# A change to a kernel

A Trainium2 kernel in raw Bass. Each change is traced through the code before it is run; then its result is given, and at the end why.

## The inputs

From the reference program:

~~~python
kernel_name = 'mk_xattn_ffn_d2_seqx_r4_5add20'
~~~

The reference program's inputs, by name, type and shape:

~~~text
x: float32 [4, 512, 256]
ctx_1024: float32 [4, 512, 256]
L0_xattn_W_diff: float32 [256, 256]
L0_xattn_b_diff: float32 [256]
L0_xattn_ln_g: float32 [256]
L0_xattn_ln_b: float32 [256]
L0_xattn_W1: float32 [1024, 256]
L0_xattn_b1: float32 [1024]
L0_xattn_W2: float32 [256, 1024]
L0_xattn_b2: float32 [256]
L0_ffn_W_in: float32 [256, 256]
L0_ffn_b_in: float32 [256]
L0_ffn_W_gate: float32 [256, 8]
L0_ffn_b_gate: float32 [8]
L0_ffn_W1: float32 [8, 256, 1024]
L0_ffn_b1: float32 [8, 1024]
L0_ffn_W2: float32 [8, 1024, 256]
L0_ffn_b2: float32 [8, 256]
L0_ffn_W_out: float32 [256, 256]
L0_ffn_b_out: float32 [256]
L1_xattn_Wq: float32 [256, 256]
L1_xattn_bq: float32 [256]
L1_xattn_Wk: float32 [256, 256]
L1_xattn_bk: float32 [256]
L1_xattn_Wv: float32 [256, 256]
L1_xattn_bv: float32 [256]
L1_xattn_Wo: float32 [256, 256]
L1_xattn_bo: float32 [256]
L1_ffn_w_red: float32 [256, 16]
L1_ffn_wg: float32 [8, 16]
L1_ffn_W1: float32 [8, 256, 512]
L1_ffn_b1: float32 [8, 512]
L1_ffn_W2: float32 [8, 512, 256]
L1_ffn_b2: float32 [8, 256]
~~~

## The kernel

This version passes the check below. Parts that the changes do not touch are left out, as marked.

~~~python
import numpy as np
import concourse.bass as bass
from concourse import mybir
from contextlib import ExitStack
from itertools import islice
F32 = mybir.dt.float32
F32R = mybir.dt.float32r
F16 = mybir.dt.float16
I32 = mybir.dt.int32
U32 = mybir.dt.uint32
ALU = mybir.AluOpType
ACT = mybir.ActivationFunctionType
AX = mybir.AxisListType
NB, TB, P, D = 4, 4, 128, 256
NT = NB * TB
S = 512
# ... lines 17 to 22 left out
NH, HD = 16, 16
# ... lines 24 to 31 left out
    def wait_ge(self, sem, value):
        if value > self.seen.get(sem.name, 0):
            self.eng.wait_ge(sem, value)
            self.seen[sem.name] = value
class Steps:
    def __init__(self, sem):
        self.sem, self.n, self.last = sem, {}, None
# ... lines 39 to 42 left out
class Bank:
    def __init__(self, ap, full, out, use):
        self.ap, self.full, self.out = ap, full, out
        self.mm, self.ev, self.before = (full, use), (out, use), (out, use - 1)
class Ring:
# ... lines 48 to 56 left out
    def rest(self, w):
        assert self.at == self.total, (self.at, self.total)
        for i, (_, _, out) in enumerate(self.banks):
# ... lines 60 to 66 left out
def beside(main, *sides, drain=True):
    due = [0.0] * len(sides)
    for _ in main:
        for i, (side, rate) in enumerate(sides):
# ... lines 71 to 95 left out
def build(nc, a, out):
    ctx = ExitStack()
    with ctx:
        sems = {}
        def sem(name):
            if name not in sems:
                sems[name] = ctx.enter_context(nc.semaphore("s_" + name))
            return sems[name]
# ... lines 104 to 141 left out
        DT = [MZ(f"DT{i}", 128, 2, S) for i in range(2)]
        LT = [MZ(f"LT{i}", 128, 2, S) for i in range(2)]
        ET = [MZ(f"ET{i}", 128, 4, S) for i in range(2)]
# ... lines 145 to 150 left out
        HT = [MZ(f"HT{i}", 128, 2, 2, S, dt=F16) for i in range(2)]
        gt_at = MZ.at
        G32 = [MZ(f"G32_{i}", 128, S) for i in range(2)]
        GT = [MZ(f"GT{i}", 128, 2, S, dt=F16) for i in range(8)]
        FZ = Zone(nc, MZ.at, MZ.end - MZ.at)
        gz = Zone(nc, gt_at, 40 * K)
        KVC = [gz(f"KVC{i}", 128, 2, S) for i in range(2)]
        KHL = [gz(f"KHL{i}", 128, 2, S, dt=F32R) for i in range(2)]
        VAB = gz("VAB", 128, 4, NH, 32)
# ... lines 160 to 163 left out
        SR = [FZ(f"SR{i}", 128, CH) for i in range(2)] + [nc.alloc_sbuf_tensor_at(f"SRs{i}", [128, CH], F32, offset=o) for i, o in enumerate(stage)]
# ... lines 165 to 170 left out
        class Experts:
            def __init__(self, L, starts, hc, n, func, b1, b2, te, rings):
# ... lines 173 to 183 left out
                self.buf = nc.dram_tensor(f"buf{L}", (n * TOK, 2 * D), F16, kind="Internal").ap()
                self.obuf = nc.dram_tensor(f"obuf{L}", (n * TOK, D), F32, kind="Internal").ap()
# ... lines 186 to 206 left out
                self.pf = zone(f"pf{L}", 128, ns, NT)
        R0 = Routing(0, 2, N0, rz0, tei0, pi0)
        GB = [nc.alloc_sbuf_tensor_at(f"GB{i}", [128, 2, D], F32, offset=MZ.start + (32 + 2 * i if i < 8 else 96 + 2 * i) * K) for i in range(NT)]
        cz = Split2(Zone(nc, WA.start, 18 * K), Zone(nc, SZ.start, 16 * K))
        MO = [cz(f"MO{i}", 128, 4, D) for i in range(2)]
        MT = [cz(f"MT{i}", 128, 2, S) for i in range(2)]
        AT = Zone(nc, MZ.start, 128 * K)
        QS = [AT(f"QS{i}", 128, 8, S, dt=F32R) for i in range(3)]
        KS = [AT(f"KS{i}", 128, 8, S, dt=F32R) for i in range(2)]
        VA = [AT(f"VA{i}", 128, 4, NH, 32) for i in range(2)]
        EZ = Split2(Zone(nc, WA.start, 18 * K), Zone(nc, SZ.start, 16 * K))
        EX = [EZ(f"EX{i}", 128, 2, S) for i in range(8)]
        LZ = Zone(nc, bin_off, K)
        ln3 = [stats(LZ, "a0", 4), stats(LZ, "a1", 12)]
        shift = [LZ("shift0", 128, 4), LZ("shift1", 128, 12)]
        MT_off, QHL_off, CX_off = WA.start + 18 * K, AT.at, AT.at + 4 * K
        QHL = [AT("QHL0", 128, 2, S, dt=F32R)]
        CX = AT("CX", 128, 4, D)
        QHL.append(nc.alloc_sbuf_tensor_at("QHL1", [128, 2, S], F32R, offset=AT.at))
        XQ = AT("XQ", 128, 4, D)
        XTR = AT("XTR", 128, 2, S)
        last_zone = AT.at
        MTR = nc.alloc_sbuf_tensor_at("MTR", [128, S], F32R, offset=MT_off)
        AZ = Zone(nc, SZ.start + 16 * K, 3 * K)
        MXB = [AZ(f"MX{i}", 128, 4, NH) for i in range(2)]
# ... lines 232 to 237 stand in the diff
        lgz1, top1, idxu1 = BZ("lgz1", 128, NT, E), BZ("top1", 128, NT, 8), BZ("idxu1", 128, NT, 8)
        scr, pi1 = BZ("scr", 128, NT), BZ("pi1", 128, 1, NT)
        tei1 = [BZ(f"tei1_{i}", 1, N1) for i in range(3)]
        exz = BZ("exz", 128, NT, E)
        lng1 = [stats(BZ, f"g{i}", 4) for i in range(2)]
        rz1 = Zone(nc, CX_off, 4 * K)
        R1 = Routing(1, 1, N1, rz1, tei1, pi1)
        HL1 = nc.alloc_sbuf_tensor_at("HL1", [128, NT, 2 * D], F16, offset=MZ.start + 16 * K)
        VA_off = MZ.start + 80 * K
        SR1 = [nc.alloc_sbuf_tensor_at(f"SR1_{i}", [128, CH], F32, offset=VA_off + 4 * K * i) for i in range(2)]
        SR2 = [nc.alloc_sbuf_tensor_at(f"SR2_{i}", [128, CH], F32, offset=VA_off + 4 * K * i) for i in range(4)]
        XT1 = nc.alloc_sbuf_tensor_at("XT1", [128, 2, S], F32, offset=QHL_off)
        XR1 = nc.alloc_sbuf_tensor_at("XR1", [16, S], F32, offset=MT_off)
        EZ1 = Split2(Zone(nc, WA.start, 18 * K), Zone(nc, SZ.start, 16 * K))
        b2m1 = EZ1("b2m1", 128, E * D)
        E1 = Experts(1, [MZ.start + 32 * K, MZ.start + 48 * K, MZ.start + 64 * K, last_zone], 4, N1, ACT.Gelu, b1m1, b2m1, tei1, EZ1)
        GB1 = [nc.alloc_sbuf_tensor_at(f"GB1_{i}", [128, D], F32, offset=MZ.start + i * K) for i in range(NT)]
        PB = [ctx.enter_context(nc.psum_tensor(f"pb{i}", [128, 1024], F32)) for i in range(4)]
        bank_ap = {i: PB[i // 2][:, i % 2 * 512:i % 2 * 512 + 512] for i in range(8)}
        bank_ap |= {"p0": PB[0][:, :], "p2": PB[1][:, :]}
        xv = a["x"].rearrange("b (t p) d -> b p t d", p=128)
        cv = a["ctx_1024"].rearrange("b (t p) d -> b p t d", p=128)
        ov = out.rearrange("b (t p) d -> p (b t) d", p=128)
        ring_of, uses = {}, {}
        for name, ids, total in (
                ("T", [0, 1], 14 * NB), ("S", [2, 3, 4], 14 * NB), ("Y", [5, 6, 7], 21 * NB + 2),
                ("eX0", [0, 1], N0), ("eU0", [2, 3, 4], 4 * N0), ("eD0", [5, 6, 7], SUB * N0), ("cT", [4, 5], 2 * NB), ("cY", [6, 7], 4 * NB),
                ("M", ["p0", "p2"], (32 + 2 + 4 + 3 + 4) * NB + 7 * (NB - 1) + 1), ("S2", [4, 5, 6], 64 * NB), ("o", [7], 4 * NB), ("R", [4, 5, 6, 7], 7 + 2),
                ("eX1", [0, 1], N1), ("eU1", [2, 3, 4], 2 * N1), ("eD1", [5, 6, 7], SUB * N1)):
            ring_of[name] = ids, [uses.get(BANK[i], 0) for i in ids], total
            for k, i in enumerate(ids):
                uses[BANK[i]] = uses.get(BANK[i], 0) + (total + len(ids) - 1 - k) // len(ids)
        def ring(name):
            return Ring(bank_ap, sem, *ring_of[name])
        def cut(hi, lo, src):
            return [(src[:, c:c + CH], hi[:, c:c + CH], lo[:, c:c + CH]) for c in range(0, hi.shape[1], CH)]
        splits = dict(a=(cut(*W1x, a["W1T"].rearrange("p c n -> p (c n)")) + cut(*W2x, a["W2T"].rearrange("p c n -> p (c n)")), SR0),
                      m=(cut(E0.w1h, E0.w1l, a["w1m0"]), SR), p=(cut(E0.w2h, E0.w2l, a["w2m0"]), SRW),
                      n=(cut(E1.w1h, E1.w1l, a["w1m1"]), SR1), o=(cut(E1.w2h, E1.w2l, a["w2m1"]), SR2))
        chunk_dma, chunk_at, slot_of, loaded_chunks, split_chunks = {}, {}, {}, {}, 0
        for tag in "ampno":
            chunks, bufs = splits[tag]
            chunk_at[tag] = split_chunks
            for i in range(len(chunks)):
                slot = slot_of[tag, i] = ("p" if tag == "p" else "w") + str(i % len(bufs))
                loaded_chunks[slot] = loaded_chunks.get(slot, 0) + 16
                chunk_dma[tag, i] = (sem("d_" + slot), loaded_chunks[slot])
            split_chunks += len(chunks)
        def hi_token(tag, i):
            return sem("w_hi"), chunk_at[tag] + i + 1
        def lo_token(tag, i=-1):
            return sem("w_lo"), chunk_at[tag] + (i if i >= 0 else len(splits[tag][0]) - 1) + 1
# ... lines 290 to 296 stand in the diff
        def nop(*_):
            return iter(())
        def skip_split(tag):
            yield from pause(1 + 2 * len(splits[tag][0]))
        def order(p):
            p["start"]()
            kvs = chain(*[p["kv"](b) for b in range(NB)])
            h0 = chain(p["pre"](0), p["s_exp"](0))
            p["kv_load"](0)
            next(h0)
            p["kv_load"](1)
            p["loads1"]()
            sp0 = p["split"]("a")
            next(sp0)
            p["loads2"]()
            beside(h0, (kvs, 1.0), drain=False)
            for b in range(NB):
                weave(chain(p["pre"](b + 1), p["s_exp"](b + 1)) if b + 1 < NB else None, p["rest"](b),
                      p["mlp"](b - 1) if b else kvs, None if b else sp0, p["moe_pre"](b - 2) if b >= 2 else None)
                if b == 0:
                    p["kv_done"]()
                if b == 2:
                    p["zero_rows"]()
            p["stage1_done"]()
            sp1 = p["split"]("m")
# ... lines 322 to 368 left out
        def sync_program(sync):
            w = Waits(sync)
            n = {}
            bO, M, S2, s2 = ring("o"), ring("M"), ring("S2"), []
            def load(name, o, i):
                n[name] = n.get(name, 0) + 16
                return sync.dma_start(o, i).then_inc(sem("d_" + name), 16)
            def start():
# ... lines 377 to 380 left out
                for i, name in enumerate(["L0_xattn_ln_g", "L0_xattn_ln_b", "L0_xattn_b_diff", "L0_xattn_b2", "L0_ffn_b_out",
# ... lines 382 to 441 left out
            def experts(M, deep):
# ... lines 443 to 445 left out
                ob_ = M.obuf.rearrange("(j s p) d -> j p s d", p=128, s=SUB)
                w.wait_ge(sem(f"d_sc{L}"), 16 * (2 - L) * NT)
                def fetch(j):
                    if j < M.n:
                        if j >= 2:
                            w.wait_ge(*eX.take().ev)
                        load(f"ex{j % 2}", M.xr[j % 2][:, :, :], bv_[j])
                def store(j):
                    for s in range(SUB):
                        w.wait_ge(*eD.take().ev)
                    load(f"eo{j % 2}", ob_[j], M.ob[j % 2][:, :, :])
                fetch(0)
                fetch(1)
                for j in range(M.n):
                    fetch(j + 2)
                    if deep and j:
                        store(j - 1)
                    if not deep:
                        store(j)
                if deep:
                    store(M.n - 1)
            def qprep(b):
                yield from pause(5)
                for c in range(2):
                    M.take()
# ... lines 471 to 485 stand in the diff
                for c in range(2):
                    w.wait_ge(sem(f"d_kw{c}"), 16 * (b + 1))
                if b >= 2:
                    for k in s2[64 * (b - 2) + 32 * half + 29:64 * (b - 2) + 32 * half + 32]:
                        w.wait_ge(*k.ev)
                sv = kd[b].rearrange("q (j r b) c n -> j q r (b c) n", j=2, r=16)
                for j in range(2):
                    for g, x in enumerate((0, 1, 0)):
                        r0 = 64 * j + 16 * g
                        load(f"ks{b % 2}{half}", KS[b % 2][r0:r0 + 16, sl, :].bitcast(F32), sv[j, x][:, sl])
            def load_v(b):
                w.wait_ge(sem("d_vw"), 16 * (b + 1))
                if b >= 2:
                    w.wait_ge(bO.banks[0][2], bO.base[0] + 4 * (b - 1))
                load(f"va{b % 2}", VA[b % 2][:, :, :, :], vd[b])
                yield
            def clear(i):
                w.wait_ge(sem("rows"), 1)
                for j in range(2):
                    load(f"one{i}", KS[i][64 * j + 48:64 * j + 49, :, :].bitcast(F32),
                         MTR[64:65, :].bitcast(F32).unsqueeze(1).to_broadcast([1, 8, S]))
                load_half(i, 0)
                load_half(i, 1)
                weave(load_v(i))
            def maxima(b, ahead=None):
                for half in range(2):
                    for t in range(4):
                        if ahead is not None and (half, t) == (1, 3):
                            load_half(ahead, 0)
                        for _ in range(4):
                            M.skip(1)
# ... lines 517 to 525 stand in the diff
                load("we", b1m1[:, :], a["b1m1"])
                load("we", wred[:, :, :], a["wred"])
                load("we", wg8[:, :], a["L1_ffn_wg"])
            def attend(b, tails):
                def tail():
                    yield from pause(4)
                    M.skip(1)
                    yield from pause(GAP + 1)
                    for c in range(2):
                        M.take()
                        yield from pause(GAP)
                    for t in range(4):
                        M.take()
                        yield from pause(2)
                for n in range(32):
                    s2.extend([S2.take(), S2.take()])
                    yield
                    if n in (12, 20, 28):
                        M.skip(1)
                    yield
                tails[b] = tail() if b < NB - 1 else pause(24)
            def gate(b):
                yield from pause(GAP)
                for n in (GAP, GAP, GAP + 1):
                    M.skip(1)
                    yield from pause(n)
# ... lines 552 to 568 left out
        def tensor_program(pe):
            w = Waits(pe)
            T, Sx, Y, psum_m = ring("T"), ring("S"), ring("Y"), ring("M")
            o, cT, cY, S2, R = ring("o"), ring("cT"), ring("cY"), ring("S2"), ring("R")
            et, lt = {}, {}
            def transpose4(r, tiles):
                k = r.take()
                w.wait_ge(*k.before)
                for i, t in enumerate(tiles):
# ... lines 578 to 591 left out
            def s_exp(b):
                w.wait_ge(*lt[b].ev)
# ... lines 594 to 601 left out
            def rest(b):
                w.wait_ge(*et[b].ev)
# ... lines 604 to 606 left out
                for t in range(4):
# ... lines 608 to 613 left out
                    if t % 2 == 1:
                        yield
                        for tt in (t - 1, t):
                            kt = T.take()
                            w.wait_ge(*kt.before)
                            w.wait_ge(*us[tt].ev)
# ... lines 620 to 624 left out
                            w.wait_ge(*kt.ev)
# ... lines 626 to 634 left out
            def mlp(b):
# ... lines 636 to 638 left out
                for hc in range(8):
# ... lines 640 to 642 left out
                    for n, (wt, i, c) in enumerate(seq):
# ... lines 644 to 648 left out
                for t in range(4):
                    k = Y.take()
                    w.wait_ge(*k.before)
                    for hc in range(8):
                        w.wait_ge(sem("g_lo"), 8 * b + hc + 1)
                        for n, (i, x) in enumerate(((0, 0), (0, 1), (1, 0))):
# ... lines 655 to 659 left out
            def project(r, src, wi, c):
                k = r.take()
                w.wait_ge(*k.before)
                for kk in range(2):
                    ins = pe.matmul(k.ap[:, 0:S], Wqkv[:, wi, kk, c * 128:(c + 1) * 128], src[:, kk, :], start=kk == 0, stop=kk == 1)
# ... lines 665 to 678 left out
            def moe_pre(b):
# ... lines 680 to 686 left out
                w.wait_ge(*kx.ev)
# ... lines 688 to 695 left out
                w.wait_ge(*kh.ev)
# ... lines 697 to 699 left out
                w.wait_ge(*kx.ev)
# ... lines 701 to 720 left out
            def experts(M, deep):
# ... lines 722 to 726 left out
                def load(j):
                    k = eX.take()
                    w.wait_ge(*k.before)
                    w.wait_ge(sem("idh"), 1)
                    w.wait_ge(*tile_dma("x", L, j))
                    kh = k.ap.bitcast(F16).rearrange("p (c n) -> p c n", c=4)
                    for s in range(SUB):
                        for c in range(4):
                            ins = pe.transpose(kh[:, c, s * 128:(s + 1) * 128], M.xr[j % 2][:, s, c * 128:(c + 1) * 128], identh[:, :])
                    ins.then_inc(k.full, 1)
                    return k
                def up(j, kx):
# ... lines 739 to 742 left out
                    w.wait_ge(*kx.ev)
                    for g in range(hc_n // 2):
                        k = eU.take()
                        w.wait_ge(*k.before)
                        for h2 in range(2):
                            hc = 2 * g + h2
                            seq = [(M.w1h, c, c) for c in range(2)] + [(M.w1h, c, 2 + c) for c in range(2)] + [(M.w1l, c, c) for c in range(2)]
                            for i, (wt, c, xc) in enumerate(seq):
# ... lines 751 to 784 left out
            def combine(b):
# ... lines 786 to 790 left out
                w.wait_ge(*k.ev)
# ... lines 792 to 799 left out
            def qprep(b):
# ... lines 801 to 806 left out
                w.wait_ge(*k.ev)
# ... lines 808 to 810 left out
            def maxima(b, ahead=None):
                for half in range(2):
                    w.wait_ge(*q_loaded(b))
                    w.wait_ge(sem(f"d_ks{b % 2}{half}"), 96 * (b // 2 + 1))
                    for t in range(4):
                        for s in range(4 * half, 4 * half + 4):
                            k = psum_m.take()
                            w.wait_ge(*k.before)
                            for j in range(2):
                                ins = pe.matmul(k.ap[:, j * S:(j + 1) * S], QS[b % 3][64 * j:64 * j + 48, s, t * 128:(t + 1) * 128],
# ... lines 821 to 824 left out
                    w.wait_ge(*k.ev)
                    transpose4(psum_m, [MXB[b % 2][:, t, 8 * half:8 * half + 8] for t in range(4)])
                    yield
            def attend(b, tails):
                box = {}
                def av(q):
                    g, kc = divmod(q, 4)
                    if kc == 0:
                        box["o"] = o.take()
                        w.wait_ge(*box["o"].before)
                        w.wait_ge(sem(f"d_va{b % 2}"), 16 * (b // 2 + 1))
                    m = 32 * b + 2 * q
                    for k in exps[2 * m:2 * m + 4]:
                        w.wait_ge(*k.ev)
                    for i in range(4):
                        ins = pe.matmul(box["o"].ap[32 * i:32 * i + 32, :], VA[b % 2][:, kc, 4 * g + i, :], EX[(m + i // 2) % len(EX)][:, i % 2, :],
                                        start=kc == 0, stop=kc == 3)
                    ins.then_inc(box["o"].full if kc == 3 else sem("av"), 1)
                    if kc == 3:
                        box[g] = box["o"]
                def norm(g, r):
                    w.wait_ge(*box[g].ev)
                    k = r.take()
                    w.wait_ge(*k.before)
                    for t in range(4):
                        ins = pe.transpose(k.ap[:, t * 128:(t + 1) * 128], OS[g % 2][:, t * 128:(t + 1) * 128], ident[:, :])
                    ins.then_inc(k.full, 1)
                    return k
# ... lines 853 to 859 stand in the diff
                        pe.matmul(k.ap, KS[b % 2][64 * j:64 * j + 49, s, kc * 128:(kc + 1) * 128], QS[b % 3][64 * j:64 * j + 49, s, :],
                                  start=True, stop=True).then_inc(k.full, 1)
                        exps.append(k)
                    yield
                    if n in (12, 20, 28):
                        norm((n - 12) // 8, psum_m)
                    if n % 2 and n >= 3:
                        av((n - 3) // 2)
                    yield
                if b == NB - 1:
                    S2.rest(w)
                def tail():
                    r = R if b == NB - 1 else psum_m
                    av(15)
                    yield
                    yield from pause(3)
                    k = norm(3, r)
                    yield from pause(GAP + 1)
                    w.wait_ge(*k.ev)
                    cx = CX[:, :, :].rearrange("p a n -> p (a n)").rearrange("p (t d) -> p t d", t=4)
                    ks = []
                    for c in range(2):
                        ks.append(transpose4(r, [cx[:, t, c * 128:(c + 1) * 128] for t in range(4)]))
                        yield from pause(GAP)
                    for t in range(4):
                        k = r.take()
                        w.wait_ge(*k.before)
                        for c in range(2):
                            w.wait_ge(*ks[c].ev)
# ... lines 889 to 898 left out
            def gate(b):
# ... lines 900 to 904 left out
                w.wait_ge(*kx.ev)
                k = psum_m.take()
                w.wait_ge(*k.before)
                for c in range(2):
                    ins = pe.matmul(k.ap[0:16, 0:S], wred[:, c, :], XT1[:, c, :], start=c == 0, stop=c == 1)
# ... lines 910 to 912 left out
                w.wait_ge(*k.ev)
# ... lines 914 to 925 left out
        def scalar_program(act):
            w = Waits(act)
            T, Sx, Y, psum_m = ring("T"), ring("S"), ring("Y"), ring("M")
            o, cT, S2, R = ring("o"), ring("cT"), ring("S2"), ring("R")
            def bank(x):
                return x[:, 0:S]
# ... lines 932 to 1002 left out
            def split(tag):
# ... lines 1004 to 1013 left out
                for i, (_, hi, _) in enumerate(chunks):
# ... lines 1015 to 1018 left out
            def moe_pre(b):
# ... lines 1020 to 1028 left out
                w.wait_ge(*kh.ev)
# ... lines 1030 to 1048 left out
                    reg = act.value_load(M.te[1][0:1, j:j + 1].bitcast(I32), min_val=0, max_val=(E - 1) * hc_n)
                    for g in range(hc_n // 2):
                        x = j * (hc_n // 2) + g
                        k = eU.take()
                        w.wait_ge(*k.mm)
                        w.wait_ge(sem(f"mid{L}"), max(x - 1, 0))
                        for h2 in range(2):
                            ins = act.activation(M.m32[x % 2][:, h2, :], k.ap[:, h2 * TOK:(h2 + 1) * TOK], M.func,
                                                 bias=M.b1[:, bass.ds(reg + 2 * g + h2, 1)], scale=1.0 / WS)
                        ins.then_inc(k.out, 1)
                    eD.skip(SUB)
                if L == 0:
                    eD.rest(w)
            def combine(b):
                yield
                for t in range(4):
                    tt = 4 * b + t
                    w.wait_ge(sem(f"d_g{b}"), 8 * 16)
                    w.wait_ge(sem("ww"), 1)
                    act.activation(MO[b % 2][:, t, :], GB[tt][:, 0, :], ACT.Copy, scale=ww[:, 0, tt:tt + 1]).then_inc(sem("mo_a"), 1)
                    if t % 2:
                        yield
                for c in range(2):
                    read_out(cT, MT[b % 2][:, c, :])
                yield
# ... lines 1074 to 1081 stand in the diff
                    ins = act.activation(XQ[:, t, :], X[:, 4 * b + t, :], ACT.Identity, scale=nt[:, at + t:at + t + 1], bias=sh[:, at + t:at + t + 1])
                ins.then_inc(sem("xq"), 1)
                yield from pause(5)
                for c in range(2):
                    read_out(psum_m, XTR[:, c, :], view=bank)
                    yield from pause(GAP)
# ... lines 1088 to 1093 stand in the diff
                for half in range(2):
                    for _ in range(16):
                        psum_m.skip(1)
                        yield
                        yield
                    psum_m.skip(1)
                    yield
            def attend(b, tails):
                for n in range(32):
                    m = 32 * b + n
                    if m >= len(EX):
                        w.wait_ge(*av_token(m - len(EX)))
                    for i in range(2):
                        k = S2.take()
                        w.wait_ge(*k.mm)
                        act.activation(EX[m % len(EX)][:, i, :], k.ap, ACT.Exp, scale=0.25).then_inc(k.out, 1)
                    yield
                    if n in (10, 18, 26):
                        read_out(o, OS[(n - 10) // 8 % 2][:, :])
                    if n in (12, 20, 28):
                        psum_m.skip(1)
                    yield
                def tail():
                    r = R if b == NB - 1 else psum_m
                    yield
                    read_out(o, OS[1][:, :])
                    yield from pause(3)
                    r.skip(1)
                    yield from pause(GAP + 1)
                    for c in range(2):
                        if c and b == NB - 1:
                            r.skip(1)
                        else:
                            read_out(r, XTR[:, c, :], view=bank)
                        yield from pause(GAP)
                    for t in range(4):
                        r.skip(1)
                        yield from pause(2)
# ... lines 1132 to 1139 stand in the diff
                k = psum_m.take()
                w.wait_ge(sem("xg"), b + 1)
                act.activation(HL1[:, 4 * b:4 * b + 4, 0:D], XQ[:, :, :], ACT.Copy).then_inc(sem("x_hi1"), 1)
                yield
                w.wait_ge(*k.mm)
                act.activation(XR1[:, :], k.ap[0:16, 0:S], ACT.Copy).then_inc(k.out, 1)
                yield from pause(GAP)
                psum_m.skip(1)
                yield
                yield from pause(GAP)
            order(dict(start=nop, kv_load=nop, loads1=nop, loads2=nop, pre=pre, s_exp=s_exp, rest=rest, mlp=mlp, kv=kv, split=split,
                       moe_pre=moe_pre, kv_done=nop, zero_rows=nop, stage1_done=nop, mlp_done=nop, route=route, route_done=nop, experts=experts,
                       combine_begin=nop, combine=combine, clear=nop, norms=nop, qprep=qprep, load_half=nop,
                       load_v=lambda b: pause(1), maxima=maxima, attend_loads=nop, attend=attend, wg_norm=lambda: psum_m.skip(1), gate=gate,
                       attend_done=nop, finish=nop))
        def vector_program(v):
            w, c = Waits(v), Steps(sem)
            T, Sx, Y, psum_m = ring("T"), ring("S"), ring("Y"), ring("M")
            cY, R = ring("cY"), ring("R")
            def rsqrt(x, n, tmp, parts=128):
                y, i1, t1, hv = (tmp[0:parts, k * n:(k + 1) * n] for k in range(4))
                w.wait_ge(*c.last)
                v.tensor_single_scalar(i1.bitcast(I32), x.bitcast(I32), 1, ALU.logical_shift_right).then_inc(*c.up("v"))
                v.tensor_scalar(hv, x, -0.5, None, ALU.mult, ALU.bypass)
                w.wait_ge(*c.last)
# ... lines 1165 to 1172 left out
            def ln_stats(tiles, of, ready=None):
                st, mv, ve, tmp = of
                for i, t in enumerate(tiles):
# ... lines 1176 to 1233 left out
            def rest(b):
                i, q, z = b % 2, Q[b % 3], UZ
                w.wait_ge(sem("qb"), b + 1)
                for t in range(4):
# ... lines 1238 to 1243 left out
                    if t % 2 == 1:
                        yield
                        for tt in (t - 1, t):
# ... lines 1247 to 1250 left out
                            f_done[tt] = ky.ev
# ... lines 1252 to 1258 left out
                for cc in range(2):
                    k = T.take()
                    w.wait_ge(*k.mm)
                    v.tensor_scalar(z[:, :, cc * 128:(cc + 1) * 128], k.ap.rearrange("p (t n) -> p t n", t=4), pp[:, cc:cc + 1], pp[:, 2 + cc:3 + cc],
                                    ALU.mult, ALU.add).then_inc(k.out, 1)
                w.wait_ge(*k.ev)
                zc = z[:, :, :].rearrange("p t (c n) -> p c t n", c=2)
                hi = HT[b % 2][:, 0, :, :].rearrange("p c (t n) -> p c t n", t=4)
                for cc in range(2):
                    ins = v.tensor_copy(hi[:, cc], zc[:, cc])
                ins.then_inc(*c.up("h_hi"))
                yield
            def mlp(b):
                q = Q[b % 3]
                if b == 0:
                    for cc in range(2):
                        w.wait_ge(sem(f"d_kw{cc}"), 16 * NB)
                    w.wait_ge(sem("d_vw"), 16 * NB)
                for hc in range(8):
                    k = Sx.take()
                    w.wait_ge(*k.ev)
# ... lines 1280 to 1283 left out
                for t in range(4):
# ... lines 1285 to 1287 left out
                    o.append(k.ev)
# ... lines 1289 to 1299 left out
            def kv(b):
                for cc in range(2):
                    k = Sx.take()
                    w.wait_ge(sem("k_hi"), 2 * b + cc + 1)
                    w.wait_ge(sem(f"d_kw{cc}"), 16 * b)
                    v.scalar_tensor_tensor(out=KHL[cc][:, 1, :], in0=k.ap, scalar=pp[:, 14 + cc:15 + cc], in1=KHL[cc][:, 0, :].bitcast(F32),
# ... lines 1306 to 1314 left out
            def split(tag):
# ... lines 1316 to 1319 left out
                for i, (_, hi, lo) in enumerate(chunks):
# ... lines 1321 to 1324 left out
            def moe_pre(b):
# ... lines 1326 to 1346 left out
                w.wait_ge(*k.ev)
# ... lines 1348 to 1357 left out
            def route(r):
# ... lines 1359 to 1393 left out
                w.wait_ge(*k2.ev)
                cur = r.tot
                for i, sh in enumerate((1, 2, 4, 8)):
# ... lines 1397 to 1407 left out
                for i, sh in enumerate((1, 2, 4)):
# ... lines 1409 to 1420 left out
                for i, f in enumerate((2 * hc * 128, hc, D)):
# ... lines 1422 to 1427 left out
                w.wait_ge(*k1.ev)
# ... lines 1429 to 1438 left out
            def experts(M, deep):
# ... lines 1440 to 1444 left out
                def load(j):
                    k = eX.take()
                    w.wait_ge(*k.mm)
                    v.tensor_copy(M.xt[j % 2][:, :, :], k.ap.bitcast(F16).rearrange("p (c n) -> p c n", c=4)).then_inc(k.out, 1)
                def up(j):
                    for g in range(hc_n // 2):
# ... lines 1451 to 1453 left out
                        w.wait_ge(*k.ev)
# ... lines 1455 to 1477 left out
            def combine_begin():
                for j in (N0 - 2, N0 - 1):
                    w.wait_ge(*tile_dma("o", 0, j))
                v.memset(MTR[64:65, :].bitcast(F32), 1.0).then_inc(*c.up("rows"))
            def combine(b):
# ... lines 1483 to 1487 left out
                                           op0=ALU.mult, op1=ALU.add).then_inc(*c.up("mo"))
                    if t % 2:
                        yield
                yield
                w.wait_ge(sem("xo"), b + 1)
                for t in range(4):
                    k = cY.take()
                    w.wait_ge(*k.mm)
                    v.tensor_tensor(X[:, 4 * b + t, :], k.ap[:, 0:D], X[:, 4 * b + t, :], ALU.add).then_inc(k.out, 1)
                    x2_done[4 * b + t] = k.ev
                    if t % 2:
                        yield
            x2_done, x3_done = {}, {}
            def norms(bs):
                ts = [4 * b + t for b in bs for t in range(4)]
                of, sh = ln3[bs[0] > 0], shift[bs[0] > 0]
                sc = ln_stats([X[:, t, :] for t in ts], of, [x2_done[t] for t in ts])
                for i, (m, r) in enumerate(sc):
                    ins = v.scalar_tensor_tensor(out=sh[:, i:i + 1], in0=m, scalar=-1.0, in1=r, op0=ALU.mult, op1=ALU.mult)
                ins.then_inc(*c.up("ln3"))
            def qprep(b):
                yield from pause(5)
                for cc in range(2):
                    psum_m.take()
                    yield from pause(GAP)
# ... lines 1513 to 1520 stand in the diff
            def maxima(b, ahead=None):
                mx = MXB[b % 2]
                for half in range(2):
                    for t in range(4):
                        for s in range(4 * half, 4 * half + 4):
                            k = psum_m.take()
                            w.wait_ge(*k.mm)
                            v.tensor_reduce(mx[:, t, 2 * s:2 * s + 2], k.ap.rearrange("p (j n) -> p j n", j=2), AX.X, ALU.max).then_inc(k.out, 1)
                            yield
# ... lines 1530 to 1536 stand in the diff
                cxv = CX[:, :, :].rearrange("p a n -> p (a n)").rearrange("p (t h d) -> p t h d", t=4, h=NH)
                def norm(g, r):
                    k, rc = r.take(), RC[g % 2]
                    w.wait_ge(*k.mm)
                    kv_ = k.ap[:, 0:S].rearrange("p (t j x) -> p t j x", t=4, j=4)
                    v.reciprocal(rc[:, :, :, 0], kv_[:, :, :, 16]).then_inc(*c.up("v"))
                    w.wait_ge(*c.last)
                    v.tensor_tensor(cxv[:, :, 4 * g:4 * g + 4, :], kv_[:, :, :, 0:16], rc[:, :, :, :].to_broadcast([128, 4, 4, 16]),
                                    ALU.mult).then_inc(k.out, 1)
                for n in range(32):
                    yield
                    if n in (12, 20, 28):
                        norm((n - 12) // 8, psum_m)
                    yield
                def tail():
                    r = R if b == NB - 1 else psum_m
                    yield
                    yield from pause(3)
                    norm(3, r)
                    yield from pause(GAP + 1)
                    for cc in range(2):
                        k = r.take()
                        if cc and b == NB - 1:
                            w.wait_ge(*k.mm)
                            v.tensor_copy(XTR[:, cc, :], k.ap).then_inc(k.out, 1)
                        yield from pause(GAP)
                    w.wait_ge(sem("xbo"), b + 1)
                    for t in range(4):
                        k = r.take()
                        w.wait_ge(*k.mm)
                        v.tensor_tensor(X[:, 4 * b + t, :], k.ap[:, 0:D], X[:, 4 * b + t, :], ALU.add).then_inc(k.out, 1)
                        x3_done[4 * b + t] = k.ev
                        yield from pause(2)
                tails[b] = tail()
            def wg_norm():
                w.wait_ge(sem("d_we"), 3 * 16)
                v.tensor_tensor(wgt[:, 0:16], wg8[:, :], wg8[:, :], ALU.mult).then_inc(*c.up("v"))
                w.wait_ge(*c.last)
                v.tensor_reduce(wgt[:, 16:17], wgt[:, 0:16], AX.X, ALU.add).then_inc(*c.up("v"))
                rsqrt(wgt[:, 16:17], 1, wgt[:, 20:24], parts=E)
                w.wait_ge(*c.last)
                v.tensor_tensor(wgt[:, 17:18], wgt[:, 16:17], wgt[:, 20:21], ALU.mult).then_inc(*c.up("v"))
                w.wait_ge(*c.last)
                v.tensor_scalar(wgt[:, 17:18], wgt[:, 17:18], 1e-4, None, ALU.max, ALU.bypass).then_inc(*c.up("v"))
                w.wait_ge(*c.last)
                v.reciprocal(wgt[:, 18:19], wgt[:, 17:18]).then_inc(*c.up("v"))
                w.wait_ge(*c.last)
                v.tensor_scalar(wgt[:, 32:48], wg8[:, :], wgt[:, 18:19], None, ALU.mult, ALU.bypass).then_inc(*c.up("wgn"))
                k = psum_m.take()
                w.wait_ge(*k.mm)
# ... lines 1587 to 1593 stand in the diff
                ins.then_inc(*c.up("xg"))
                yield from pause(GAP)
                for cc in range(2):
                    psum_m.take()
                    yield from pause(GAP)
                psum_m.take()
                yield
                yield from pause(GAP)
                k = psum_m.take()
                yield
                w.wait_ge(*k.mm)
                v.tensor_copy(lgz1[:, 4 * b:4 * b + 4, :], k.ap[:, 0:4 * E].rearrange("p (t e) -> p t e", e=E)).then_inc(k.out, 1)
                w.wait_ge(*k.ev)
                for t in range(4 * b, 4 * b + 4):
                    ins = v.max(top1[:, t, :], lgz1[:, t, :])
                ins.then_inc(*c.up("v"))
                w.wait_ge(*c.last)
                for t in range(4 * b, 4 * b + 4):
                    ins = v.max_index(idxu1[:, t, :].bitcast(U32), top1[:, t, :], lgz1[:, t, :])
                ins.then_inc(*c.up("top1"))
                yield from pause(GAP)
            def finish():
                for t in range(NT):
                    w.wait_ge(sem(f"d_g{t // 4}"), (8 + 4) * 16)
                    ins = v.scalar_tensor_tensor(out=X[:, t, :], in0=GB1[t][:, :], scalar=scr[:, t:t + 1], in1=X[:, t, :], op0=ALU.mult, op1=ALU.add)
# ... lines 1619 to 1625 left out
        def pool_program(pool):
            w = Waits(pool)
            Sx, Y = ring("S"), ring("Y")
# ... lines 1629 to 1671 left out
            def kv(b):
                for c in range(2):
                    k = Sx.take()
                    w.wait_ge(*k.ev)
# ... lines 1676 to 1681 left out
                w.wait_ge(*k.ev)
# ... lines 1683 to 1698 left out
                w.wait_ge(sem(f"x_lo{L}"), NB)
                rows, buf = (HL, E0.buf) if L == 0 else (HL1, E1.buf)
                for t in range(NT):
                    for s in range(r.ns):
                        pool.indirect_dma_start(out=buf, out_offset=bass.IndirectOffsetOnAxis(ap=r.pi[:, s, t:t + 1].bitcast(U32), axis=0),
                                                in_=rows[:, t, :], in_offset=None).then_inc(sem(f"d_sc{L}"), 16)
                if L == 0:
                    for b in range(NB):
                        x = X[:, 4 * b:4 * b + 4, :]
                        pool.tensor_tensor(x, x, bout.unsqueeze(1).to_broadcast([128, 4, D]), ALU.add).then_inc(sem("xo"), 1)
            def gather(obuf, pi, s, t, dst):
                pool.indirect_dma_start(out=dst, out_offset=None, in_=obuf,
                                        in_offset=bass.IndirectOffsetOnAxis(ap=pi[:, s, t:t + 1].bitcast(U32), axis=0)).then_inc(sem(f"d_g{t // 4}"), 16)
            def combine(b):
                for j in (N0 - 2, N0 - 1):
                    w.wait_ge(*tile_dma("o", 0, j))
                for t in range(4 * b, 4 * b + 4):
                    for s in range(2):
                        gather(E0.obuf, pi0, s, t, GB[t][:, s, :])
                yield
                yield from pause(5)
            def qprep(b):
                yield from pause(5 + 2 * GAP)
                x = X[:, 4 * b:4 * b + 4, :]
                w.wait_ge(sem("xq"), b + 1)
# ... lines 1724 to 1729 stand in the diff
            def gate(b):
                yield from pause(3 * GAP)
                w.wait_ge(sem("x_hi1"), b + 1)
                hs = HL1[:, 4 * b:4 * b + 4, :]
                pool.tensor_tensor(hs[:, :, D:2 * D], XQ[:, :, :], hs[:, :, 0:D], ALU.subtract).then_inc(sem("x_lo1"), 1)
                yield from pause(2 * GAP + 2)
            def finish():
                for j in (N1 - 2, N1 - 1):
                    w.wait_ge(*tile_dma("o", 1, j))
                for t in range(NT):
                    gather(E1.obuf, pi1, 0, t, GB1[t][:, :])
            order(dict(start=nop, kv_load=nop, loads1=nop, loads2=nop, pre=pre, s_exp=s_exp, rest=rest, mlp=mlp, kv=kv, split=skip_split,
                       moe_pre=moe_pre, kv_done=nop, zero_rows=nop, stage1_done=nop, mlp_done=nop, route=route, route_done=nop, experts=lambda *_: None,
                       combine_begin=nop, combine=combine, clear=nop, norms=nop, qprep=qprep, load_half=nop,
                       load_v=lambda b: pause(1), maxima=lambda b, ahead=None: pause(66), attend_loads=nop, attend=attend, wg_norm=nop, gate=gate,
                       attend_done=nop, finish=finish))
        block = ctx.enter_context(nc.Block())
        block.sync(sync_program)
        block.gpsimd(pool_program)
        block.scalar(scalar_program)
        block.vector(vector_program)
        block.tensor(tensor_program)
def layouts(v):
    f = np.float32
    c = np.ascontiguousarray
# ... lines 1755 to 1782 left out
    d["ctxT"] = c(v["ctx_1024"].reshape(NB, S, 2, 128).transpose(0, 3, 2, 1))
# ... lines 1784 to 1792 left out
def kernel(**inputs):
# ... lines 1794 to 1797 left out
    aps = {n: nc.dram_tensor("in_" + n, x.shape, mybir.dt.from_np(x.dtype), kind="ExternalInput").ap()
           for n, x in arrays.items()}
    out = nc.dram_tensor("out_0", (NB, S, D), F32, kind="ExternalOutput").ap()
# ... lines 1801 to 1803 left out
~~~

## The check

Each version is built for the chip and then run in the instruction-level simulator with its race detector on. The run must end, and the outputs must be finite and agree with the reference within bounds. A version can fail by a data race, a semaphore race, a deadlock, NaN or inf, wrong values, a read of memory that it has not written, or a refusal by the build. The simulator fills memory that was never written with NaN and refuses most reads of bytes that still belong to an earlier tile.

## Change 1, to the kernel above

~~~diff
--- before.py
+++ after.py
@@ -232,6 +232,8 @@
         RC = [AZ(f"RC{i}", 128, 4, 4, 1) for i in range(2)]
         OS = [nc.alloc_sbuf_tensor_at(f"OS{i}", [128, S], F32, offset=o) for i, o in enumerate((Win_off, Wout_off))]
         kd = nc.dram_tensor("kd", (NB, 2, 128, 2, S), F32, kind="Internal").ap()
+        qd = nc.dram_tensor("qd", (NB, 2, 128, 2, S), F32, kind="Internal").ap()
+        md = nc.dram_tensor("md", (NB, NH, S), F32, kind="Internal").ap()
         vd = nc.dram_tensor("vd", (NB, 128, 4, NH, 32), F32, kind="Internal").ap()
         BZ = Zone(nc, bc_off, 5 * K)
         b1m1, wgT, wgt = BZ("b1m1", 128, 32), BZ("wgT", 16, E), BZ("wgt", E, 64)
@@ -290,7 +292,7 @@
         def tile_dma(what, L, j):
             return sem(f"d_e{what}{j % 2}"), 16 * (j // 2 + 1 + (0, (N0 + 1 - j % 2) // 2)[L])
         def q_loaded(b):
-            return sem(f"d_qs{b % 2}"), 768 * (b // 2 + 1)
+            return sem(f"d_qs{b % 2}"), 96 * (b // 2 + 1)
         def av_token(m):
             n = m // 2
             return (sem("mm_7"), ring_of["o"][1][0] + n // 4 + 1) if n % 4 == 3 else (sem("av"), n // 4 * 3 + n % 4 + 1)
@@ -471,15 +473,7 @@
                     yield from pause(GAP)
                 for c in range(2):
                     w.wait_ge(*M.take().ev)
-                    if b == 3:
-                        for k in s2[61:64]:
-                            w.wait_ge(*k.ev)
-                    for j in range(2):
-                        for g, x in enumerate((0, 0, 1)):
-                            for i in range(4):
-                                r0 = 64 * j + 16 * g
-                                load(f"qs{b % 2}", QS[b % 3][r0:r0 + 16, 2 * i + c, :].bitcast(F32),
-                                     QHL[c][64 * j + i:64 * j + 64:4, x, :].bitcast(F32))
+                    load(f"qw{c}", qd[b].rearrange("q p c n -> p q c n")[:, :, c, :], QHL[c][:, :, :].bitcast(F32))
                     yield from pause(GAP)
             def load_half(b, half):
                 sl = slice(4 * half, 4 * half + 4)
@@ -517,9 +511,11 @@
                             yield
                             yield
                     w.wait_ge(*M.take().ev)
-                    for h in range(8):
-                        r0 = 64 * (h % 2) + 48
-                        load("qm", QS[b % 3][r0:r0 + 1, 4 * half + h // 2, :].bitcast(F32), MTR[h:h + 1, :].bitcast(F32))
+                    load("md", md[b][8 * half:8 * half + 8], MTR[0:8, :].bitcast(F32))
+                    w.wait_ge(sem("d_md"), n["md"])
+                    for j in range(2):
+                        load(f"qm{b % 2}{half}", QS[b % 3][64 * j + 48:64 * j + 49, 4 * half:4 * half + 4, :].bitcast(F32),
+                             md[b].rearrange("(s j) n -> j s n", j=2)[j:j + 1, 4 * half:4 * half + 4])
                     yield
             def attend_loads():
                 w.wait_ge(sem("xo"), NB)
@@ -853,7 +849,7 @@
                 w.wait_ge(sem(f"d_one{b % 2}"), 32)
                 for n in range(32):
                     g, kc, s = n // 8, n % 8 // 2, n // 8 * 2 + n % 2
-                    w.wait_ge(sem("d_qm"), 128 * (2 * b + g // 2 + 1))
+                    w.wait_ge(sem(f"d_qm{b % 2}{g // 2}"), 32 * (b // 2 + 1))
                     for j in range(2):
                         k = S2.take()
                         w.wait_ge(*k.before)
@@ -1074,8 +1070,7 @@
                 yield from pause(2)
             def qprep(b):
                 w.wait_ge(sem("ln3"), 2 if b else 1)
-                if b:
-                    w.wait_ge(*q_loaded(b - 1))
+                w.wait_ge(sem("d_qw1"), 16 * b)
                 at = 4 * (b - 1) if b else 0
                 mv, nt, sh = ln3[b > 0][1], ln3[b > 0][3], shift[b > 0]
                 for t in range(4):
@@ -1088,6 +1083,7 @@
                 for c in range(2):
                     k = psum_m.take()
                     w.wait_ge(*k.mm)
+                    w.wait_ge(sem(f"d_qw{c}"), 16 * b)
                     act.activation(QHL[c][:, 0, :], k.ap[:, 0:S], ACT.Identity, bias=pp[:, 12 + c:13 + c]).then_inc(sem("q_hi"), 1)
                     yield from pause(GAP)
             def maxima(b, ahead=None):
@@ -1132,8 +1128,8 @@
                 tails[b] = tail()
             def gate(b):
                 yield from pause(GAP)
-                w.wait_ge(*q_loaded(NB - 1))
-                w.wait_ge(sem("d_qm"), 128 * 2 * NB)
+                w.wait_ge(sem("d_qw0"), 16 * NB)
+                w.wait_ge(sem("d_md"), 16 * 2 * NB)
                 for c in range(2):
                     read_out(psum_m, XT1[:, c, :], view=bank)
                     yield from pause(GAP)
@@ -1513,8 +1509,7 @@
                 for cc in range(2):
                     k = psum_m.take()
                     w.wait_ge(sem("q_hi"), 2 * b + cc + 1)
-                    if b:
-                        w.wait_ge(*q_loaded(b - 1))
+                    w.wait_ge(sem(f"d_qw{cc}"), 16 * b)
                     v.scalar_tensor_tensor(out=QHL[cc][:, 1, :], in0=k.ap[:, 0:S], scalar=pp[:, 12 + cc:13 + cc], in1=QHL[cc][:, 0, :].bitcast(F32),
                                            op0=ALU.add, op1=ALU.subtract).then_inc(k.out, 1)
                     yield from pause(GAP)
@@ -1530,7 +1525,7 @@
                             yield
                     k = psum_m.take()
                     w.wait_ge(*k.mm)
-                    w.wait_ge(sem("d_qm"), 128 * (2 * b + half))
+                    w.wait_ge(sem("d_md"), 16 * (2 * b + half))
                     v.tensor_scalar(MTR[0:8, :], k.ap[0:8, 0:S], -1.0, None, ALU.mult, ALU.bypass).then_inc(k.out, 1)
                     yield
             def attend(b, tails):
@@ -1587,7 +1582,7 @@
                 v.tensor_copy(wgT[:, :], k.ap[0:16, 0:E]).then_inc(k.out, 1)
             def gate(b):
                 sc = ln_stats([X[:, 4 * b + t, :] for t in range(4)], lng1[b % 2], [x3_done[4 * b + t] for t in range(4)])
-                w.wait_ge(*q_loaded(NB - 1))
+                w.wait_ge(sem("d_qw1"), 16 * NB)
                 w.wait_ge(sem("x_lo1"), b)
                 for t in range(4):
                     ins = v.tensor_scalar(XQ[:, t, :], X[:, 4 * b + t, :], *sc[t], ALU.subtract, ALU.mult)
@@ -1724,6 +1719,15 @@
                 w.wait_ge(sem("d_wp"), 8 * 16)
                 pool.tensor_tensor(x, x, bo.unsqueeze(1).to_broadcast([128, 4, D]), ALU.add).then_inc(sem("xbo"), 1)
                 yield from pause(2 * GAP)
+                for c in range(2):
+                    w.wait_ge(sem(f"d_qw{c}"), 16 * (b + 1))
+                if b == 3:
+                    w.wait_ge(*av_token(31))
+                sv = qd[b].rearrange("q (j r b) c n -> j q r (b c) n", j=2, r=16)
+                for j in range(2):
+                    for g, x in enumerate((0, 0, 1)):
+                        r0 = 64 * j + 16 * g
+                        pool.dma_start(QS[b % 3][r0:r0 + 16, :, :].bitcast(F32), sv[j, x]).then_inc(sem(f"d_qs{b % 2}"), 16)
             def attend(b, tails):
                 tails[b] = pause(24)
                 yield from pause(64)
~~~

### Trace

**1. The hunks in order.**
- Internal DRAM `qd` (4,2,128,2,512) and `md` (4,16,512) are added.
- `q_loaded` becomes 96 per use of a parity.
- Sync `qprep`: 24 loads per `c` and the `s2[61:64]` wait go; one store QHL[c] → qd on `d_qw{c}` comes.
- Sync `maxima`: MTR → md on `d_md`, a wait, then two loads md → QS row 48 on `d_qm{b%2}{half}`.
- PE `attend`: waits on those four semaphores.
- Scalar `qprep` and `gate`: waits move to `d_qw`, `d_md`.
- Vector `qprep`, `maxima`, `gate`: the same.
- Pool `qprep`: waits, then six DMAs qd → QS on `d_qs{b%2}`.

**2. Counts.** The old code issued 2·2·3·4 = 48 loads per b, 768. Now `for j in range(2)` × `(0, 0, 1)` gives 6, which is 96. For b=0,1 the target is 96; for b=2,3 it is 192. `d_qw{c}` rises 16 per b, to 64 = `16 * NB`. `d_md` rises 16 per half, to 128 = `16 * 2 * NB`. `d_qm{b%2}{half}` rises 32 per use: 32 for b=0,1, 64 for b=2,3, equal to `32 * (b // 2 + 1)`. In `attend`, s = 2g + n%2, so g//2 names the half of s. All agree.

**3. Does the qd route keep the layout?** QHL[c][p,q,n] goes to qd[b][q,p,c,n]. The view `"q (j r b) c n -> j q r (b c) n"` has p = 64j + 4r + i with i in 0..3, and slot 2i+c. Strides are 1024 for i and 512 for c, so the merge is regular. The removed load put `QHL[c][64j+i:64j+64:4]` at slot `2 * i + c`, rows r0+r: the same. Group order (0,0,1) is kept. Source `sv[j, x]` is [16,8,512] and the destination [16,8,512]. Both are F32 after the bitcast, so no cast arises, and a plain DMA on the GpSimd queue is legal.

**4. Does md keep the head order?** MTR rows 0..7 go to md[b] rows 8·half..8·half+7. `"(s j) n -> j s n"` reads head 2s+j; for half 1, j=1, s=4..7 that is heads 9, 11, 13, 15. The old code sent h to row 48+64(h%2), slot 4·half+h//2: h=1 → head 9 → slot 4. They match. Shapes are [1,4,512] on both sides.

**5. DRAM read after write.** The Trainium skill's DMA page says two DMAs on one queue are not ordered and the completion semaphore is what orders them. For md, `w.wait_ge(sem("d_md"), n["md"])` stands between store and loads, at the full count. For qd, pool waits on both `d_qw0` and `d_qw1` at 16(b+1). Each b has its own part of both tensors, and no part is rewritten.

**6. Overwriting QHL.** QHL0 starts at 96K of MZ; QHL1 and XQ both start at 104K. Scalar's XQ write for b waits `d_qw1` ≥ 16b, so the store of QHL1 from b-1 has read it. Scalar's QHL[c] hi write and vector's lo write each wait `d_qw{c}` ≥ 16b. At b=0 these are zero. In `gate`, XT1 sits on QHL0: scalar waits `d_qw0` 64. XQ sits on QHL1: vector waits `d_qw1` 64. XR1 sits on MTR rows 0..15: scalar waits `d_md` 128. Vector's MTR write waits 16(2b+half), one store for each earlier half.

**7. The removed `s2[61:64]` wait.** For b=3 the destination is QS[0], which attend(0) reads. Pool waits `av_token(31)`: n=15, so `mm_7` at base+4. The four `o` groups of attend(0) each raise it once at `kc == 3`, the fourth by `av(15)` in its tail. The printed PE code places that after all 64 score matmuls of b=0, and the TensorE page says matmuls complete in program order. So the reads are over. The row-48 write comes from sync, which no longer waits itself: it waits for the vector evacuation of maxima(3)'s transposes, PE issued those after `q_loaded(3)`, and pool issued that DMA after `av_token(31)`. Covered.

**8. First use of the QS bytes.** QS[2] is at 32..48K, over GB[0..7]. Pool's DMA for b=2 follows `d_qw` 48, hence sync's qprep(2) store, hence scalar's `ln3` ≥ 2 and the combined rows. QS[0] and QS[1] inherit sync's past through the same semaphore, and pool itself waited the last expert stores in `combine`. HL1 at 16..32K covers QS[1]; scalar has waited every score of attend(1), so `gate` is safe if it runs after that.

**9. Can b=2 increments meet the wait for b=0 on `d_qs0`?** Scalar formerly waited `q_loaded(b - 1)`; that fence is gone. Pool issues b=2 only after `d_qw` 48, which follows PE's projection for qprep(2). If PE has passed maxima(0) by then, its `d_qs0` ≥ 96 wait came first. The scheduling lines of `order` are left out. Three QS and two KS buffers, and `ahead` loads of K inside `maxima`, fit attend(b) beside maxima(b+1) and qprep(b+2), which gives the needed order. The same applies to b=1 and 3. This closes by that inference only.

**10. `d_qw`, `d_md` and `d_qm` races.** The store of b+1 in slot c follows vector's evacuation, which follows its own `d_qw{c}` 16(b+1) wait, so the earlier 16 had all landed. Sync waits each md store before the next. `d_qm00` for b=2 follows maxima(2) on PE, reached after attend(0)'s waits in the same schedule.

**11. Can pool's new waits hang?** Pool reaches them after `5 + 2 * GAP` and `2 * GAP` pauses, at step 5+4GAP; sync stores c=0 and c=1 at 5+2GAP and 5+3GAP. Those stores need PE, scalar and vector work, none waiting on pool's QS DMA of that b. Pool's `av_token(31)` needs attend(0)'s tail, whose needs are exps of b=0. PE first waits on pool's b=3 DMA in maxima(3). No printed cycle exists. Whether an unseen line still names `d_qm` cannot be checked.

**12. Weighing.** Layouts, counts, WAR and RAW edges close on printed lines. The riskiest new access is pool's write of QS[0] at b=3, closed by `w.wait_ge(*av_token(31))`. The remaining doubt is the parity of `d_qs` under the omitted schedule. The forecast is a pass.

Verdict before the run: it passes the check (chance of passing: 83 in 100).

### Result

The version passed the check. It also gave the right result on a Trainium2 chip.

## Why change 1 passed

A near version failed with a semaphore race:

~~~text
SemaphoreRace: SP (I-646) increments semaphore 164:s_d_qm from 96 to 112 and is not ordered after PE (I-16569)'s wait for it >= 96, which can be met by SP (I-630) (incremented it to 80), SP (I-631) (incremented it to 96) and also by SP (I-631) (incremented it to 96) and this update: on hardware the wait may pass after either.
~~~

From that version to this one:

~~~diff
--- before.py
+++ after.py
@@ -515,5 +515,5 @@
                     w.wait_ge(sem("d_md"), n["md"])
                     for j in range(2):
-                        load("qm", QS[b % 3][64 * j + 48:64 * j + 49, 4 * half:4 * half + 4, :].bitcast(F32),
+                        load(f"qm{b % 2}{half}", QS[b % 3][64 * j + 48:64 * j + 49, 4 * half:4 * half + 4, :].bitcast(F32),
                              md[b].rearrange("(s j) n -> j s n", j=2)[j:j + 1, 4 * half:4 * half + 4])
                     yield
@@ -850,5 +850,5 @@
                 for n in range(32):
                     g, kc, s = n // 8, n % 8 // 2, n // 8 * 2 + n % 2
-                    w.wait_ge(sem("d_qm"), 32 * (2 * b + g // 2 + 1))
+                    w.wait_ge(sem(f"d_qm{b % 2}{g // 2}"), 32 * (b // 2 + 1))
                     for j in range(2):
                         k = S2.take()
~~~

The easiest break is in counting the row-48 loads. The code drops vector's `w.wait_ge(sem("d_qm"), 128 * (2 * b + half))`. In the passing kernel that line let the next half's loads start only once the earlier ones had landed. The new `d_md` waits cover only the store to `md`.

The near version kept one `d_qm`. Its wait for 96 is b=1, half 0: 32 · (2 + 0 + 1). I-630 and I-631 raise it to 80 and 96, and I-646, the next load on that semaphore, takes 96 to 112. From 64, I-631 and I-646 also make 96, so PE could pass before I-630 landed. This rule is in the message, and the Trainium skill's DMA page also warns against two DMAs in flight on one semaphore.

`load(f"qm{b % 2}{half}", ...)` gives each parity and half its own count, with 32 meaning both its loads. Reuse at b+2 is ordered by printed lines. PE's maxima(b+2) waits `d_ks{b % 2}{half}`. Sync's `load_half` issues those loads after `s2` scores of attend(b), which PE issues after its `d_qm` wait. The row-48 loads follow that maxima's evacuation.

The trace in hindsight. The forecast was right. Step 7's "no longer waits itself" overlooks `load_half`, where sync still waits `s2[61:64]` for b=2, half 1. Recounted: 2·3 loads make 96, `d_qw` ends at 64, `d_md` at 128, and QHL1 and XQ both start at 104K.

Step 10 comes nearest to the deciding place, but closes `d_qm` by "in the same schedule". The printed `d_ks` wait and the `s2` wait in `load_half` close it, provided that sync's attend(b) has filled `s2` by then. The trace never asks what a single `d_qm` would do once vector's wait is gone.

Step 9 rests on inference about the omitted `order`, step 8 partly on when `gate` runs, and step 11 leaves unseen uses of `d_qm` open. The pass settles these doubts for the simulator, and the right result on the chip agrees for that run.

To carry over. When a change removes a wait that held back later DMAs on a shared semaphore, check whether a later DMA's increments can fill an earlier threshold. With one semaphore per slot, find the line that orders each slot's reuse after the earlier wait or after the increments that it counted.
